# A change to a kernel

A Trainium2 kernel in raw Bass. Each change is traced through the code before it is run; then its result is given, and at the end why.

## The inputs

From the reference program:

~~~python
kernel_name = 'mk_cond_resid_d1_seqx_r4_2e2794'
_drawn_inputs = setup_inputs
def setup_inputs(seed: int=0):
    np.random.seed(seed)
    _w = jnp.asarray
    def _rec_inputs():
        import jax
        import jax.numpy as jnp
        _rk = jax.random.key(seed)
        x = 8.748e-05 + 1 * jax.random.normal(jax.random.fold_in(_rk, 1), (16, 256, 512), jnp.float32)
        _lenS = 256 - jax.random.randint(jax.random.fold_in(_rk, 7), (16,), 0, max(1, 256 // 4) + 1, jnp.int32)
        _lenS2 = 256 - jax.random.randint(jax.random.fold_in(_rk, 8), (16,), 0, max(1, 256 // 4) + 1, jnp.int32)
        cond_2048 = -9.80646e-05 + 1.00041 * jax.random.normal(jax.random.fold_in(_rk, 11), (16, 512), jnp.float32)
        return (x, cond_2048)
    x, cond_2048 = _rec_inputs()
    def _L0_cond_setup():
        import jax, jax.numpy as jnp
        import numpy as np
        DT = 0.01
        EPSILON = 0.08
        ALPHA = 0.7
        BETA = 0.8
        CLAMP = 20.0
        B, T, N = (64, 128, 512)
        def _derivative(q, p, drive, coupling, bias):
            i_couple = jnp.tanh(q) @ coupling.T
            dq = q - q ** 3 / 3.0 - p + drive + i_couple + bias
            dp = EPSILON * (q + ALPHA - BETA * p)
            return (dq, dp)
        def _rk4_step(q, p, drive, coupling, bias):
            dq1, dp1 = _derivative(q, p, drive, coupling, bias)
            dq2, dp2 = _derivative(q + 0.5 * DT * dq1, p + 0.5 * DT * dp1, drive, coupling, bias)
            dq3, dp3 = _derivative(q + 0.5 * DT * dq2, p + 0.5 * DT * dp2, drive, coupling, bias)
            dq4, dp4 = _derivative(q + DT * dq3, p + DT * dp3, drive, coupling, bias)
            q_next = q + DT / 6.0 * (dq1 + 2 * dq2 + 2 * dq3 + dq4)
            p_next = p + DT / 6.0 * (dp1 + 2 * dp2 + 2 * dp3 + dp4)
            q_next = jnp.clip(q_next, -CLAMP, CLAMP)
            p_next = jnp.clip(p_next, -CLAMP, CLAMP)
            return (q_next, p_next)
        key = jax.random.key(seed)
        k1, k2, k3, k4 = jax.random.split(key, 4)
        return {'q0': jax.random.normal(k1, (B, N), dtype=jnp.float32), 'p0': jax.random.normal(k2, (B, N), dtype=jnp.float32), 'input_drive_seq': jax.random.normal(k3, (B, T, N), dtype=jnp.float32), 'coupling': jax.random.normal(k4, (N, N), dtype=jnp.float32) * 0.01, 'bias': jnp.zeros((N,), dtype=jnp.float32)}
    _L0_cond_all = _L0_cond_setup()
    _L0_cond_in = {k: v for k, v in _L0_cond_all.items() if k in ('coupling', 'bias')}
    del _L0_cond_all
    return {'x': x, 'cond_2048': cond_2048, 'L0_cond_coupling': _L0_cond_in['coupling'], 'L0_cond_bias': _L0_cond_in['bias']}
def setup_inputs(seed=0):
    import zlib
    import numpy as np
    out = dict(_drawn_inputs(seed))
    spreads = {'L0_cond_bias': (0.0, 0.1)}
    factors = {}
    for name, (base, spread) in spreads.items():
        noise = np.random.default_rng([zlib.crc32(name.encode()), seed]).standard_normal(out[name].shape)
        drawn = base * np.exp(spread * noise) if base else spread * noise
        out[name] = jnp.asarray(drawn.astype(out[name].dtype))
    for name, factor in factors.items():
        out[name] = (out[name] * factor).astype(out[name].dtype)
    return out
~~~

## The kernel

This version passes the check below. Lines that stand in the diff are not repeated here, as marked.

~~~python
import concourse.bass as bass
from concourse import mybir
from contextlib import ExitStack
fp32 = mybir.dt.float32
fp16 = mybir.dt.float16
u32 = mybir.dt.uint32
ALU = mybir.AluOpType
ACT = mybir.ActivationFunctionType
# ... lines 9 to 17 stand in the diff
    J = N // P
    F = J * B
    K = 4
    CH = 4
    NCH = T // CH
    ROWS = B * CH
    SG = K * CH
    x_chunks = x.rearrange("b (c t) n -> c b t n", t=CH)
    out_chunks = out.rearrange("b (c t) (h jj n) -> c jj b t h n", t=CH, jj=2, n=P)
    ctx = ExitStack()
# ... lines 28 to 35 stand in the diff
        c_nat = sb("c_nat", [P, J, N])
        w_scaled = sb("w_scaled", [P, N])
        w_rest = sb("w_rest", [P, N])
        w_hi = sb("w_hi", [P, J, N], fp16)
        w_lo = sb("w_lo", [P, J, N], fp16)
# ... lines 41 to 48 stand in the diff
        x_nat = sb("x_nat", [ROWS, N])
        x_t = sb("x_t", [P, CH, F])
        x3 = sb("x3", [P, 3, F])
        drive3 = sb("drive3", [P, 3, F])
        y_t = sb("y_t", [P, F * CH])
        y_nat = sb("y_nat", [P, J // 2, P])
        q_in = sb("q_in", [P, K, F])
        q0 = sb("q0", [P, F])
        p_in = sb("p_in", [P, K, F])
# ... lines 58 to 64 stand in the diff
        base = sb("base", [P, K, F])
# ... lines 66 to 72 stand in the diff
        dq_twice = sb("dq_twice", [P, F])
# ... lines 74 to 99 stand in the diff
                body(i, False, False)
            body(NCH - 1, False, True)
        block = ctx.enter_context(nc.Block())
        @block.sync
        def _(sp):
            sp.dma_start(c_nat[:, :, :], coupling.rearrange("(j p) m -> p j m", p=P)).then_inc(coupling_in, 16)
            sp.dma_start(cond_nat[:, :], cond).then_inc(cond_in, 16)
            sp.dma_start(bias_nat[:, :], bias.rearrange("(j p) -> j p", p=P)).then_inc(bias_in, 16)
            sp.dma_start(x_nat[:, :], x_chunks[0]).then_inc(x_in, 16)
            def chunk(i, first, last):
                if not last:
                    sp.wait_ge(x_turned, i + 1)
                if not first:
                    store(i - 1)
                    sp.wait_ge(y_stored, 32 * i)
                if not last:
                    sp.dma_start(x_nat[:, :], x_chunks[i + 1]).then_inc(x_in, 16)
            def store(c):
                sp.wait_ge(y_out_ready, c + 1)
                for jj in range(2):
                    sp.dma_start(out_chunks[c, jj], y_nat[jj * ROWS:(jj + 1) * ROWS, :, :]).then_inc(y_stored, 16)
            over_chunks(sp, chunk)
            store(NCH - 1)
            sp.wait_ge(y_stored, 32 * NCH)
        @block.tensor
        def _(pe):
            pe.wait_ge(ident_ready, 1)
            pe.wait_ge(cond_in, 16)
            for j in range(J):
                pe.transpose(setup_ps[:, j * B:(j + 1) * B], cond_nat[:, j * P:(j + 1) * P], ident[0:B, 0:B])
            pe.wait_ge(bias_in, 16)
            pe.transpose(setup_ps[:, F:F + J], bias_nat[:, :], ident[0:J, 0:J]).then_inc(setup_turned, 1)
            pe.wait_ge(coupling_in, 16)
            for k in range(J):
                if k >= 2:
                    pe.wait_ge(weights_taken, k - 1)
                for j in range(J):
                    last = pe.transpose(wt_ps[k % 2][:, j * P:(j + 1) * P], c_nat[:, j, k * P:(k + 1) * P], ident[:, :])
                last.then_inc(weights_turned, 1)
            def turn_x(c):
                for j in range(J):
                    last = pe.transpose(x_ps[:, j * ROWS:(j + 1) * ROWS], x_nat[:, j * P:(j + 1) * P],
                                        ident[0:ROWS, 0:ROWS])
                last.then_inc(x_turned, 1)
            def turn_y(c):
                pe.wait_ge(y_done, CH * (c + 1))
                for h in range(J // 2):
                    last = pe.transpose(y_ps[:, h, :], y_t[:, h * P:(h + 1) * P], ident[:, :])
                last.then_inc(y_turned, 1)
# ... lines 149 to 197 stand in the diff
                        step = CH * i + s
                        tanh_parts(SG * i + K * s + k, k, step)
                        if k == 2 and not (last and s == CH - 1):
                            act.wait_ge(drive_ready, step + 1)
                            if s == CH - 1:
                                act.wait_ge(x_turned, i + 2)
                            take_x(step + 1, (s + 1) % CH)
                        if s == 0 and k == 3 and not first:
                            take_y(i - 1)
            def take_y(c):
                act.wait_ge(y_turned, c + 1)
# ... lines 209 to 215 stand in the diff
            pool.wait_ge(ident_zeroed, 1)
            nc.gpsimd.affine_select(out=ident[:, :], in_=ident[:, :], compare_op=ALU.not_equal, fill=1.0, base=0,
                                    pattern=[[-1, P]], channel_multiplier=1).then_inc(ident_ready, 1)
            pool.wait_ge(top_of_rows, 1)
            nc.gpsimd.partition_all_reduce(c_top[:, 3:4], c_top[:, 2:3], P, bass.bass_isa.ReduceOp.max).then_inc(top_of_all, 1)
            pool.wait_ge(bias_ready, 1)
            def add_bias(step):
                pool.wait_ge(x_next, step + 1)
# ... lines 224 to 256 stand in the diff
        def _(dve):
            links = [0]
            def link(ins):
                links[0] += 1
                ins.then_inc(setup_chain, 1)
                dve.wait_ge(setup_chain, links[0])
            dve.wait_ge(coupling_in, 16)
            link(dve.tensor_reduce(c_top[:, 0:1], c_nat[:, :, :], AX.XY, ALU.max))
            link(dve.tensor_reduce(c_top[:, 1:2], c_nat[:, :, :], AX.XY, ALU.min))
# ... lines 266 to 371 stand in the diff
                    for k in range(K):
                        n = SG * i + K * s + k
                        step = CH * i + s
                        close(n, k)
                        if k < K - 1:
                            ahead(n + 1, k + 1, step)
                        elif not (last and s == CH - 1):
                            ahead(n + 1, 0, step + 1)
            over_chunks(dve, chunk)
            clip_q(K * T)
_INS = ["x", "cond_2048", "L0_cond_coupling", "L0_cond_bias"]
def kernel(**inputs):
    import numpy as _np
    import concourse.bacc as _bacc
    from concourse import mybir as _mybir
    from concourse.bass_utils import run_bass_kernel_spmd as _run
    nc = _bacc.Bacc("TRN2", target_bir_lowering=False, num_devices=1)
    arrays, args = {}, []
    for name in _INS:
        a = _np.ascontiguousarray(inputs[name])
        arrays[f"in_{name}"] = a
        args.append(nc.dram_tensor(f"in_{name}", a.shape, _mybir.dt.from_np(a.dtype), kind="ExternalInput").ap())
    shape = tuple(inputs["x"].shape)
    args.append(nc.dram_tensor("out_0", shape, _mybir.dt.float32, kind="ExternalOutput").ap())
    build(nc, *args)
    r = _run(nc, [arrays], core_ids=[0])
    return r.results[0]["out_0"]
~~~

## The check

Each version is built for the chip and then run in the instruction-level simulator with its race detector on. The run must end, and the outputs must be finite and agree with the reference within bounds. A version can fail by a data race, a semaphore race, a deadlock, NaN or inf, wrong values, a read of memory that it has not written, or a refusal by the build. The simulator fills memory that was never written with NaN and refuses most reads of bytes that still belong to an earlier tile. The race detector takes semaphore waits and drains, with what follows from them, as order. Queue order serves between TensorE's matmuls and transposes, except in the row-tile case below; on another engine it does not order a compute instruction's write after an earlier compute instruction's read, whatever the distance. It also counts as data races, when nothing orders them, two engines on one PSUM bank and 32-partition quadrant, reads included; two matmuls from different row tiles of one tiling mode into one bank and quadrant; and two Pool instructions in which different Q7 cores both read or both write the same 16 partitions, the cores being counted from each operand's start partition. A wait on an engine's compute instruction covers its earlier compute instructions. Most reads of SBUF or PSUM bytes last written under another tensor's name are refused, padding included.

## Change 1, to the kernel above

~~~diff
--- before.py
+++ after.py
@@ -9,9 +9,9 @@
 AX = mybir.AxisListType
 DT, EPSILON, ALPHA, BETA, CLAMP = 0.01, 0.08, 0.7, 0.8, 20.0
 LO = 2048.0
-STEP_H = [0.5 * DT, 0.5 * DT, DT, DT / 6]
-SCALE_OF = [0, 0, 1, 2]
 H3 = [0.5 * DT, DT, DT / 6]
+H_OF = [0, 0, 1, 2]
+G_TIMES = [H3[m] / H3[0] for m in H_OF]
 def build(nc, x, cond, coupling, bias, out):
     B, T, N = x.shape
     P = 128
@@ -28,8 +28,14 @@
     with ctx:
         def sb(name, shape, dt=fp32):
             return ctx.enter_context(nc.sbuf_tensor(name, shape, dt))
-        def pb(name, shape):
-            return ctx.enter_context(nc.psum_tensor(name, shape, fp32))
+        def bank(name, *shape):
+            whole = ctx.enter_context(nc.psum_tensor(name, [P, 512], fp32))
+            size = 1
+            for n in shape:
+                size *= n
+            letters = "abc"[:len(shape)]
+            return whole[:, 0:size].rearrange(f"p ({' '.join(letters)}) -> p {' '.join(letters)}",
+                                              **dict(zip(letters, shape)))
         def sem(name):
             return ctx.enter_context(nc.semaphore(name))
         ident = sb("ident", [P, P])
@@ -41,8 +47,8 @@
         c_top = sb("c_top", [P, 4])
         inv_s = sb("inv_s", [P, 1])
         s_up = sb("s_up", [P, 1])
-        g_hi_scale = sb("g_hi_scale", [P, 3])
-        g_lo_scale = sb("g_lo_scale", [P, 3])
+        scales = sb("scales", [P, 4])
+        bounds = sb("bounds", [P, 2])
         cond_nat = sb("cond_nat", [B, N])
         bias_nat = sb("bias_nat", [J, P])
         bias3 = sb("bias3", [P, 3, F])
@@ -58,7 +64,8 @@
         p_new = sb("p_new", [P, F])
         t_hilo = sb("t_hilo", [P, J, 2, B], fp16)
         t_full = sb("t_full", [P, F])
-        t_hi_up = sb("t_hi_up", [P, F], fp16)
+        spare = sb("spare", [P, 1])
+        t_lo_top = sb("t_lo_top", [P, 2])
         q_sq = sb("q_sq", [P, F])
         cubic = sb("cubic", [P, F])
         q_drive3 = sb("q_drive3", [P, 3, F])
@@ -66,7 +73,7 @@
         pre = sb("pre", [P, K, F])
         part = sb("part", [P, F])
         leak = sb("leak", [P, K, F])
-        alpha2 = sb("alpha2", [P, 2, F])
+        alpha3 = sb("alpha3", [P, 3, F])
         p_off = sb("p_off", [P, 2, F])
         base_last = sb("base_last", [P, F])
         dq = sb("dq", [P, 3, F])
@@ -74,26 +81,32 @@
         dq_sum2 = sb("dq_sum2", [P, F])
         dq_sum = sb("dq_sum", [P, F])
         leak_twice = sb("leak_twice", [P, 2, F])
-        leak_sum = sb("leak_sum", [P, 3, F])
-        wt_ps = [pb("wt_ps0", [P, N]), pb("wt_ps1", [P, N])]
-        g_ps = pb("g_ps", [P, J, 2, B])
-        x_ps = pb("x_ps", [P, F * CH])
-        y_ps = pb("y_ps", [P, J // 2, P])
-        setup_ps = pb("setup_ps", [P, F + J])
+        leak_sum = sb("leak_sum", [P, 4, F])
+        q_true = sb("q_true", [P, F])
+        wt_ps = [bank("wt_ps0", N), bank("wt_ps1", N)]
+        g_ps = [bank("g_ps0", J // 2, 2, B), bank("g_ps1", J // 2, 2, B)]
+        x_ps = bank("x_ps", F * CH)
+        y_ps = bank("y_ps", J // 2, P)
+        setup_ps = bank("setup_ps", F + J)
         ident_zeroed, ident_ready = sem("ident_zeroed"), sem("ident_ready")
         coupling_in, cond_in, bias_in = sem("coupling_in"), sem("cond_in"), sem("bias_in")
         top_of_rows, top_of_all, setup_chain = sem("top_of_rows"), sem("top_of_all"), sem("setup_chain")
         weights_turned, weights_taken = sem("weights_turned"), sem("weights_taken")
-        setup_turned, bias_ready, p_start = sem("setup_turned"), sem("bias_ready"), sem("p_start")
+        setup_turned, bias_ready, scales_ready = sem("setup_turned"), sem("bias_ready"), sem("scales_ready")
         x_in, x_turned = sem("x_in"), sem("x_turned")
         y_turned, y_out_ready, y_stored = sem("y_turned"), sem("y_out_ready"), sem("y_stored")
         x_next, drive_ready, q_clipped, p_clipped = sem("x_next"), sem("drive_ready"), sem("q_clipped"), sem("p_clipped")
-        p_off_ready, y_done, pool_prev = sem("p_off_ready"), sem("y_done"), sem("pool_prev")
-        sums_ready, dq_doubled, leak_doubled, leak_sum_a = (sem("sums_ready"), sem("dq_doubled"), sem("leak_doubled"), sem("leak_sum_a"))
-        drives_added, step_sum, p_summed = sem("drives_added"), sem("step_sum"), sem("p_summed")
-        q_ready, leak_ready, th_hi, th_full = sem("q_ready"), sem("leak_ready"), sem("th_hi"), sem("th_full")
-        th_hi_up, th_lo, sq_ready, cubic_ready = sem("th_hi_up"), sem("th_lo"), sem("sq_ready"), sem("cubic_ready")
-        pre_ready, coupled, part_ready = sem("pre_ready"), sem("coupled"), sem("part_ready")
+        p_off_ready, q_drive_ready, q_unscaled = sem("p_off_ready"), sem("q_drive_ready"), sem("q_unscaled")
+        y_done, sum_chain, sums_ready = sem("y_done"), sem("sum_chain"), sem("sums_ready")
+        step_sum, p_summed = sem("step_sum"), sem("p_summed")
+        leak_ready, sq_ready, cubic_ready, pre_ready = (sem("leak_ready"), sem("sq_ready"), sem("cubic_ready"),
+                                                        sem("pre_ready"))
+        q_ready, th_hi, th_full, th_lo = ([sem(f"{name}{h}") for h in range(2)]
+                                          for name in ("q_ready", "th_hi", "th_full", "th_lo"))
+        coupled, part_ready = ([sem(f"{name}{h}") for h in range(2)] for name in ("coupled", "part_ready"))
+        HJ, HF = J // 2, F // 2
+        def half(t, h):
+            return t[:, h * HF:(h + 1) * HF].rearrange("p (j b) -> p j b", j=HJ)
         def over_chunks(eng, body):
             body(0, True, False)
             with eng.Fori(1, NCH - 1) as i:
@@ -149,49 +162,67 @@
             pe.wait_ge(x_in, 16)
             turn_x(0)
             pe.wait_ge(weights_taken, J)
+            def block_products(j, k, w, out_cols, t_cols, start=False, stop=False):
+                return pe.matmul(g_ps[j // HJ][:, j % HJ, out_cols, :], w[:, k, j * P:(j + 1) * P], t_hilo[:, k, t_cols, :],
+                                 start=start, stop=stop, skip_group_check=True)
             def couple(n):
-                pe.wait_ge(th_hi, n + 1)
-                for j in range(J):
-                    for k in range(J):
-                        pe.matmul(g_ps[:, j, 1, :], w_lo[:, k, j * P:(j + 1) * P], t_hilo[:, k, 0, :],
-                                  start=(j == 0 and k == 0), stop=False, skip_group_check=True)
-                pe.wait_ge(th_lo, n + 1)
-                for j in range(J):
-                    for k in range(J):
-                        last = pe.matmul(g_ps[:, j, :, :], w_hi[:, k, j * P:(j + 1) * P], t_hilo[:, k, :, :],
-                                         start=False, stop=(j == J - 1 and k == J - 1), skip_group_check=True)
-                last.then_inc(coupled, 1)
+                for h in range(2):
+                    pe.wait_ge(th_hi[h], n + 1)
+                    for j in range(J):
+                        for k in range(h * HJ, (h + 1) * HJ):
+                            block_products(j, k, w_lo, 1, 0, start=(j % HJ == 0 and k == 0))
+                for jh in range(2):
+                    for h in range(2):
+                        if jh == 0:
+                            pe.wait_ge(th_lo[h], n + 1)
+                        for j in range(jh * HJ, (jh + 1) * HJ):
+                            for k in range(h * HJ, (h + 1) * HJ):
+                                last = block_products(j, k, w_hi, slice(0, 2), slice(0, 2), stop=(k == J - 1))
+                    last.then_inc(coupled[jh], 1)
             def chunk(i, first, last):
                 for s in range(CH):
                     for k in range(K):
-                        if s == CH - 1 and k == 0 and not last:
+                        if s == CH - 1 and k == 1 and not last:
+                            pe.wait_ge(th_hi[0], SG * i + K * s + k + 1)
                             pe.wait_ge(x_in, 16 * (i + 2))
                         couple(SG * i + K * s + k)
                         if s == 0 and k == 2 and not first:
                             turn_y(i - 1)
-                        if s == CH - 1 and k == 0 and not last:
+                        if s == CH - 1 and k == 1 and not last:
                             turn_x(i + 1)
             over_chunks(pe, chunk)
             turn_y(NCH - 1)
         @block.scalar
         def _(act):
             act.preload_act_table(ACT.Tanh)
+            act.wait_ge(scales_ready, 1)
+            scale_regs = []
+            for m in range(4):
+                reg = act.alloc_register(f"scale{m}")
+                act.reg_load(reg, scales[0:1, m:m + 1].bitcast(u32))
+                scale_regs.append(reg)
+            one_over_s, s_h = scale_regs[0], scale_regs[1:]
             def take_x(step, s):
                 src = x_ps[:, s:F * CH:CH]
                 act.copy(x_t[:, s, :], src)
                 for m in range(3):
-                    last = act.mul(x3[:, m, :], src, H3[m])
+                    last = act.activation(x3[:, m, :], src, ACT.Copy, scale=s_h[m])
                 last.then_inc(x_next, 1)
             act.wait_ge(x_turned, 1)
             take_x(0, 0)
             def tanh_parts(n, k, step):
-                act.wait_ge(q_ready, n + 1)
-                q = q_in[:, k, :].rearrange("p (j b) -> p j b", j=J)
-                act.activation(t_hilo[:, :, 0, :], q, ACT.Tanh).then_inc(th_hi, 1)
-                act.activation(t_full[:, :], q_in[:, k, :], ACT.Tanh).then_inc(th_full, 1)
+                for h in range(2):
+                    act.wait_ge(q_ready[h], n + 1)
+                    act.activation(t_hilo[:, h * HJ:(h + 1) * HJ, 0, :], half(q_in[:, k, :], h), ACT.Tanh,
+                                   scale=one_over_s).then_inc(th_hi[h], 1)
+                    act.activation(t_full[:, h * HF:(h + 1) * HF], q_in[:, k, h * HF:(h + 1) * HF], ACT.Tanh,
+                                   scale=one_over_s).then_inc(th_full[h], 1)
                 if k == 0:
                     act.wait_ge(q_clipped, step + 1)
-                act.activation(q_sq[:, :], q0[:, :] if k == 0 else q_in[:, k, :], ACT.Square).then_inc(sq_ready, 1)
+                act.activation(q_sq[:, :], q0[:, :] if k == 0 else q_in[:, k, :], ACT.Square,
+                               scale=one_over_s).then_inc(sq_ready, 1)
+                if k == 0:
+                    act.activation(q_true[:, :], q0[:, :], ACT.Copy, scale=one_over_s).then_inc(q_unscaled, 1)
             def chunk(i, first, last):
                 for s in range(CH):
                     for k in range(K):
@@ -209,7 +240,10 @@
                 act.copy(y_nat[:, :, :], y_ps[:, :, :]).then_inc(y_out_ready, 1)
             over_chunks(act, chunk)
             act.wait_ge(y_stored, 32 * (NCH - 1))
+            act.wait_ge(q_clipped, T + 1)
+            act.activation(q_true[:, :], q0[:, :], ACT.Copy, scale=one_over_s).then_inc(q_unscaled, 1)
             take_y(NCH - 1)
+        LINKS = 10
         @block.gpsimd
         def _(pool):
             nc.gpsimd.memset(ident[:, :], 0.0).then_inc(ident_zeroed, 1)
@@ -224,33 +258,51 @@
                 pool.tensor_tensor(drive3[:, :, :], x3[:, :, :], bias3[:, :, :], ALU.add).then_inc(drive_ready, 1)
             add_bias(0)
             def finish_step(step, s):
-                pool.wait_ge(q_clipped, step + 2)
-                pool.tensor_tensor(y_t[:, s:F * CH:CH], q0[:, :], x_t[:, s, :], ALU.add).then_inc(y_done, 1)
+                pool.wait_ge(q_unscaled, step + 2)
+                pool.tensor_tensor(y_t[:, s:F * CH:CH], q_true[:, :], x_t[:, s, :], ALU.add).then_inc(y_done, 1)
             def chunk(i, first, last):
                 for s in range(CH):
                     step = CH * i + s
                     n = SG * i + K * s
+                    links = [0]
+                    def link(ins):
+                        links[0] += 1
+                        ins.then_inc(sum_chain, 1)
+                        return LINKS * step + links[0]
+                    def add(dst, a, b):
+                        return pool.tensor_tensor(dst, a, b, ALU.add)
                     pool.wait_ge(p_clipped, step + 1)
-                    pool.tensor_tensor(p_off[:, :, :], p_in[:, 0, :].unsqueeze(1).broadcast_to([P, 2, F]),
-                                       alpha2[:, :, :], ALU.add).then_inc(p_off_ready, 1)
+                    add(p_off[:, :, :], p_in[:, 0, :].unsqueeze(1).broadcast_to([P, 2, F]),
+                        alpha3[:, 0:2, :]).then_inc(p_off_ready, 1)
+                    pool.wait_ge(q_clipped, step + 1)
+                    pool.wait_ge(drive_ready, step + 1)
+                    add(q_drive3[:, :, :], drive3[:, :, :],
+                        q0[:, :].unsqueeze(1).broadcast_to([P, 3, F])).then_inc(q_drive_ready, 1)
+                    pool.wait_ge(leak_ready, n + 1)
+                    l0 = link(add(leak_sum[:, 0, :], leak[:, 0, :], alpha3[:, 2, :]))
                     if not (first and s == 0):
                         finish_step(step - 1, (s - 1) % CH)
                     pool.wait_ge(leak_ready, n + 2)
-                    pool.tensor_tensor(dq[:, 0, :], q_in[:, 1, :], q0[:, :], ALU.subtract)
-                    pool.tensor_tensor(leak_twice[:, 0, :], leak[:, 1, :], leak[:, 1, :], ALU.add).then_inc(leak_doubled, 1)
-                    pool.wait_ge(leak_doubled, 2 * step + 1)
-                    pool.tensor_tensor(leak_sum[:, 0, :], leak_twice[:, 0, :], leak[:, 0, :], ALU.add).then_inc(leak_sum_a, 1)
+                    d0 = link(pool.tensor_tensor(dq[:, 0, :], q_in[:, 1, :], q0[:, :], ALU.subtract))
+                    l1 = link(add(leak_twice[:, 0, :], leak[:, 1, :], leak[:, 1, :]))
+                    pool.wait_ge(sum_chain, l1)
+                    l2 = link(add(leak_sum[:, 1, :], leak_twice[:, 0, :], leak_sum[:, 0, :]))
                     pool.wait_ge(leak_ready, n + 3)
-                    pool.tensor_tensor(dq[:, 1, :], q_in[:, 2, :], q0[:, :], ALU.subtract).then_inc(dq_doubled, 1)
-                    pool.tensor_tensor(leak_twice[:, 1, :], leak[:, 2, :], leak[:, 2, :], ALU.add).then_inc(leak_doubled, 1)
-                    pool.wait_ge(dq_doubled, 2 * step + 1)
-                    pool.tensor_tensor(dq_twice[:, :], dq[:, 1, :], dq[:, 1, :], ALU.add).then_inc(dq_doubled, 1)
-                    pool.wait_ge(leak_doubled, 2 * step + 2)
-                    pool.tensor_tensor(leak_sum[:, 1, :], leak_twice[:, 1, :], leak_sum[:, 0, :], ALU.add)
-                    pool.wait_ge(dq_doubled, 2 * step + 2)
-                    pool.tensor_tensor(dq_sum2[:, :], dq_twice[:, :], dq[:, 0, :], ALU.add).then_inc(sums_ready, 1)
+                    d1 = link(pool.tensor_tensor(dq[:, 1, :], q_in[:, 2, :], q0[:, :], ALU.subtract))
+                    l3 = link(add(leak_twice[:, 1, :], leak[:, 2, :], leak[:, 2, :]))
+                    pool.wait_ge(sum_chain, l3)
+                    link(add(dq_twice[:, :], dq[:, 1, :], dq[:, 1, :]))
+                    d2 = link(add(leak_sum[:, 2, :], leak_twice[:, 1, :], leak_sum[:, 1, :]))
+                    pool.wait_ge(sum_chain, d2)
+                    link(add(dq_sum2[:, :], dq_twice[:, :], dq[:, 0, :]))
                     if not (last and s == CH - 1):
                         add_bias(step + 1)
+                    pool.wait_ge(leak_ready, n + 4)
+                    d3 = link(pool.tensor_tensor(dq[:, 2, :], q_in[:, 3, :], q0[:, :], ALU.subtract))
+                    add(leak_sum[:, 3, :], leak[:, 3, :], leak_sum[:, 2, :])
+                    pool.wait_ge(sum_chain, d3)
+                    add(dq_sum[:, :], dq_sum2[:, :], dq[:, 2, :]).then_inc(sums_ready, 1)
+                    assert links[0] == LINKS
             over_chunks(pool, chunk)
             finish_step(T - 1, CH - 1)
         @block.vector
@@ -266,106 +318,106 @@
             dve.scalar_tensor_tensor(c_top[:, 2:3], c_top[:, 1:2], -1.0, c_top[:, 0:1], ALU.mult,
                                      ALU.max).then_inc(top_of_rows, 1)
             dve.wait_ge(top_of_all, 1)
-            link(dve.tensor_scalar(inv_s[:, :], c_top[:, 3:4], 2.0 ** -100, None, ALU.max))
+            link(dve.tensor_scalar(inv_s[:, :], c_top[:, 3:4], H3[0], 2.0 ** -60, ALU.mult, ALU.max))
             link(dve.tensor_scalar(s_up[:, :].bitcast(u32), inv_s[:, :].bitcast(u32), 0x7F800000, None, ALU.bitwise_and))
             link(dve.tensor_scalar(inv_s[:, :], s_up[:, :], 2.0 ** -14, None, ALU.mult))
             link(dve.reciprocal(s_up[:, :], inv_s[:, :]))
             for m in range(3):
-                link(dve.tensor_scalar(g_hi_scale[:, m:m + 1], inv_s[:, :], H3[m], None, ALU.mult))
-                link(dve.tensor_scalar(g_lo_scale[:, m:m + 1], inv_s[:, :], H3[m] / LO, None, ALU.mult))
+                link(dve.tensor_scalar(scales[:, 1 + m:2 + m], s_up[:, :], H3[m], None, ALU.mult))
+            link(dve.tensor_scalar(bounds[:, 0:1], s_up[:, :], CLAMP, None, ALU.mult))
+            link(dve.tensor_scalar(bounds[:, 1:2], s_up[:, :], -CLAMP, None, ALU.mult))
+            dve.tensor_copy(scales[:, 0:1], inv_s[:, :]).then_inc(scales_ready, 1)
             dve.wait_ge(setup_turned, 1)
             for m in range(3):
                 bias_cols = setup_ps[:, F:F + J].unsqueeze(2).broadcast_to([P, J, B])
-                link(dve.tensor_scalar(bias3[:, m, :].rearrange("p (j b) -> p j b", j=J), bias_cols, H3[m], None, ALU.mult))
-            for m in range(2):
-                link(dve.memset(alpha2[:, m, :], H3[m] * EPSILON * ALPHA))
-            dve.tensor_copy(p_in[:, 0, :], setup_ps[:, 0:F]).then_inc(p_clipped, 1)
-            dve.tensor_copy(q_in[:, 0, :], setup_ps[:, 0:F]).then_inc(bias_ready, 1)
+                link(dve.tensor_scalar(bias3[:, m, :].rearrange("p (j b) -> p j b", j=J), bias_cols, scales[:, 1 + m:2 + m], None,
+                                       ALU.mult))
+            for m, a in enumerate((H3[0] * EPSILON * ALPHA, H3[1] * EPSILON * ALPHA, 6 * ALPHA)):
+                link(dve.memset(part[:, :], a))
+                link(dve.tensor_scalar(alpha3[:, m, :], part[:, :], s_up[:, 0:1], None, ALU.mult))
+            dve.tensor_scalar(p_in[:, 0, :], setup_ps[:, 0:F], s_up[:, 0:1], None, ALU.mult).then_inc(p_clipped, 1)
+            dve.tensor_scalar(q_in[:, 0, :], setup_ps[:, 0:F], s_up[:, 0:1], None, ALU.mult).then_inc(bias_ready, 1)
             for k in range(J):
                 dve.wait_ge(weights_turned, k + 1)
-                link(dve.tensor_scalar(w_scaled[:, :], wt_ps[k % 2][:, :], s_up[:, 0:1], None, ALU.mult))
+                link(dve.tensor_scalar(w_scaled[:, :], wt_ps[k % 2][:, :], H3[0], s_up[:, 0:1], ALU.mult, ALU.mult))
                 link(dve.tensor_copy(w_hi[:, k, :], w_scaled[:, :]))
                 link(dve.scalar_tensor_tensor(w_rest[:, :], w_hi[:, k, :], -1.0, w_scaled[:, :], ALU.mult, ALU.add))
                 dve.tensor_scalar(w_lo[:, k, :], w_rest[:, :], LO, None, ALU.mult).then_inc(weights_taken, 1)
                 dve.wait_ge(weights_taken, k + 1)
-            dve.sem_inc(q_ready, 1)
+            for h in range(2):
+                dve.sem_inc(q_ready[h], 1)
             def clip_q(n):
-                dve.wait_ge(q_ready, n + 1)
-                dve.tensor_scalar(q0[:, :], q_in[:, 0, :], CLAMP, -CLAMP, ALU.min, ALU.max).then_inc(q_clipped, 1)
-            def split_tanh(n):
-                dve.wait_ge(th_hi, n + 1)
-                dve.tensor_scalar(t_hi_up[:, :].rearrange("p (j b) -> p j b", j=J), t_hilo[:, :, 0, :], LO, None,
-                                  ALU.mult).then_inc(th_hi_up, 1)
-                dve.wait_ge(th_hi_up, n + 1)
-                dve.wait_ge(th_full, n + 1)
-                dve.scalar_tensor_tensor(t_hilo[:, :, 1, :], t_full[:, :].rearrange("p (j b) -> p j b", j=J), LO,
-                                         t_hi_up[:, :].rearrange("p (j b) -> p j b", j=J), ALU.mult,
-                                         ALU.subtract).then_inc(th_lo, 1)
+                dve.wait_ge(q_ready[1], n + 1)
+                dve.tensor_scalar(q0[:, :], q_in[:, 0, :], bounds[:, 0:1], bounds[:, 1:2], ALU.min,
+                                  ALU.max).then_inc(q_clipped, 1)
+            def split_tanh(h):
+                dve.tensor_tensor_reduce(t_hilo[:, h * HJ:(h + 1) * HJ, 1, :], half(t_full, h),
+                                         t_hilo[:, h * HJ:(h + 1) * HJ, 0, :], LO, 0.0, ALU.subtract, ALU.max,
+                                         t_lo_top[:, h:h + 1]).then_inc(th_lo[h], 1)
+            def take_leak(k, q):
+                dve.scalar_tensor_tensor(leak[:, k, :], p_in[:, k, :], -BETA, q, ALU.mult,
+                                         ALU.add).then_inc(leak_ready, 1)
+            def next_p(k):
+                return dve.scalar_tensor_tensor(p_in[:, k + 1, :], leak[:, k, :], H3[H_OF[k]] * EPSILON,
+                                                p_off[:, H_OF[k], :], ALU.mult, ALU.add)
+            def less_p(k):
+                dve.scalar_tensor_tensor(base[:, k, :], p_in[:, k, :], -H3[H_OF[k]], q_drive3[:, H_OF[k], :],
+                                         ALU.mult, ALU.add)
             def take_cubic(n, q):
                 dve.wait_ge(sq_ready, n + 1)
                 dve.scalar_tensor_tensor(cubic[:, :], q_sq[:, :], -3.0, q, ALU.add, ALU.mult).then_inc(cubic_ready, 1)
             def take_pre(k, base_k):
-                return dve.scalar_tensor_tensor(pre[:, k, :], cubic[:, :], -STEP_H[k] / 3.0, base_k, ALU.mult, ALU.add)
-            def take_leak(n, k, q):
-                return dve.scalar_tensor_tensor(leak[:, k, :], p_in[:, k, :], -BETA, q, ALU.mult, ALU.add).then_inc(leak_ready, 1)
-            def next_p(k):
-                return dve.scalar_tensor_tensor(p_in[:, k + 1, :], leak[:, k, :], STEP_H[k] * EPSILON,
-                                                p_off[:, SCALE_OF[k], :], ALU.mult, ALU.add)
-            def less_p(out_, k, m):
-                return dve.scalar_tensor_tensor(out_, p_in[:, k, :], -H3[m], q_drive3[:, m, :], ALU.mult, ALU.add)
+                dve.scalar_tensor_tensor(pre[:, k, :], cubic[:, :], -H3[H_OF[k]] / 3.0, base_k, ALU.mult,
+                                         ALU.add).then_inc(pre_ready, 1)
             def ahead(n, k, step):
+                q = q0[:, :] if k == 0 else q_in[:, k, :]
                 if k == 0:
                     clip_q(n)
+                dve.wait_ge(th_full[0], n + 1)
+                if k == 0:
                     dve.wait_ge(q_clipped, step + 1)
-                    dve.wait_ge(drive_ready, step + 1)
-                    q0_3 = q0[:, :].unsqueeze(1).broadcast_to([P, 3, F])
-                    dve.tensor_tensor(q_drive3[:, :, :], drive3[:, :, :], q0_3, ALU.add)
-                    take_leak(n, 0, q0[:, :])
-                    split_tanh(n)
-                    less_p(base[:, 0, :], 0, 0)
-                    dve.wait_ge(p_off_ready, step + 1)
-                    next_p(0)
-                    take_cubic(n, q0[:, :])
+                else:
+                    dve.wait_ge(q_ready[1], n + 1)
+                take_leak(k, q)
+                split_tanh(0)
+                dve.wait_ge(th_full[1], n + 1)
+                if k == 0:
+                    dve.memset(spare[:, :], 0.0)
+                else:
+                    less_p(k)
+                split_tanh(1)
+                if k == 0:
+                    dve.wait_ge(q_drive_ready, step + 1)
+                    less_p(0)
+                if k < K - 1:
+                    dve.wait_ge(leak_ready, n + 1)
+                    next_p(k)
+                    take_cubic(n, q)
                     dve.wait_ge(cubic_ready, n + 1)
-                    take_pre(0, base[:, 0, :]).then_inc(pre_ready, 1)
-                    less_p(base[:, 1, :], 1, 0)
-                elif k in (1, 2):
-                    dve.wait_ge(q_ready, n + 1)
-                    take_leak(n, k, q_in[:, k, :])
-                    split_tanh(n)
-                    next_p(k)
-                    take_cubic(n, q_in[:, k, :])
-                    dve.wait_ge(cubic_ready, n + 1)
-                    take_pre(k, base[:, k, :]).then_inc(pre_ready, 1)
-                    less_p(base[:, k + 1, :], k + 1, SCALE_OF[k + 1])
+                    take_pre(k, base[:, k, :])
                 else:
-                    dve.wait_ge(q_ready, n + 1)
-                    take_leak(n, 3, q_in[:, 3, :])
-                    dve.tensor_tensor(dq[:, 2, :], q_in[:, 3, :], q0[:, :], ALU.subtract)
-                    split_tanh(n)
+                    take_cubic(n, q)
                     dve.wait_ge(sums_ready, step + 1)
-                    dve.tensor_tensor(dq_sum[:, :], dq_sum2[:, :], dq[:, 2, :], ALU.add)
-                    dve.tensor_tensor(leak_sum[:, 2, :], leak[:, 3, :], leak_sum[:, 1, :], ALU.add).then_inc(drives_added, 1)
-                    take_cubic(n, q_in[:, 3, :])
-                    dve.wait_ge(cubic_ready, n + 1)
                     dve.scalar_tensor_tensor(base_last[:, :], dq_sum[:, :], 1.0 / 3.0, base[:, 3, :], ALU.mult,
                                              ALU.add).then_inc(step_sum, 1)
-                    dve.scalar_tensor_tensor(p_new[:, :], leak_sum[:, 2, :], DT * EPSILON / 6.0, p_off[:, 1, :],
+                    dve.scalar_tensor_tensor(p_new[:, :], leak_sum[:, 3, :], DT * EPSILON / 6.0, p_in[:, 0, :],
                                              ALU.mult, ALU.add).then_inc(p_summed, 1)
                     dve.wait_ge(step_sum, step + 1)
-                    take_pre(3, base_last[:, :]).then_inc(pre_ready, 1)
+                    take_pre(3, base_last[:, :])
                     dve.wait_ge(p_summed, step + 1)
-                    dve.tensor_scalar(p_in[:, 0, :], p_new[:, :], CLAMP, -CLAMP, ALU.min, ALU.max).then_inc(p_clipped, 1)
+                    dve.tensor_scalar(p_in[:, 0, :], p_new[:, :], bounds[:, 0:1], bounds[:, 1:2], ALU.min,
+                                      ALU.max).then_inc(p_clipped, 1)
             def close(n, k):
-                dve.wait_ge(pre_ready, n + 1)
-                dve.wait_ge(coupled, n + 1)
-                m = SCALE_OF[k]
-                v = lambda t: t.rearrange("p (j b) -> p j b", j=J)
-                dve.scalar_tensor_tensor(v(part[:, :]), g_ps[:, :, 1, :], g_lo_scale[:, m:m + 1], v(pre[:, k, :]),
-                                         ALU.mult, ALU.add).then_inc(part_ready, 1)
-                dve.wait_ge(part_ready, n + 1)
-                dve.scalar_tensor_tensor(v(q_in[:, (k + 1) % K, :]), g_ps[:, :, 0, :], g_hi_scale[:, m:m + 1],
-                                         v(part[:, :]), ALU.mult, ALU.add).then_inc(q_ready, 1)
+                for h in range(2):
+                    dve.wait_ge(coupled[h], n + 1)
+                    if h == 0:
+                        dve.wait_ge(pre_ready, n + 1)
+                    dve.scalar_tensor_tensor(half(part, h), g_ps[h][:, :, 1, :], G_TIMES[k] / LO,
+                                             half(pre[:, k, :], h), ALU.mult, ALU.add).then_inc(part_ready[h], 1)
+                for h in range(2):
+                    dve.wait_ge(part_ready[h], n + 1)
+                    dve.scalar_tensor_tensor(half(q_in[:, (k + 1) % K, :], h), g_ps[h][:, :, 0, :], G_TIMES[k],
+                                             half(part, h), ALU.mult, ALU.add).then_inc(q_ready[h], 1)
             ahead(0, 0, 0)
             def chunk(i, first, last):
                 for s in range(CH):
~~~

### Trace

1. The diff, in order.
 - Constants: `H3`, `H_OF` and `G_TIMES` replace the step tables.
 - `bank` gives each PSUM tensor a whole [128, 512] bank. `g_ps` becomes two banks, so seven in all (`wt_ps` 2, `g_ps` 2, `x_ps`, `y_ps`, `setup_ps`).
 - SBUF: `scales`, `bounds`, `spare`, `t_lo_top`, `alpha3`, `q_true` are new and `leak_sum` has 4 planes.
 - Semaphores: `q_ready`, `th_hi`, `th_full`, `th_lo`, `coupled`, `part_ready` become pairs; `q_unscaled`, `q_drive_ready`, `sum_chain`, `scales_ready` are new.
 - PE: `couple` is split over k halves and output halves; `turn_x` moves to k == 1.
 - ACT: register scales, half tanhs, `q_true`.
 - Pool: `q_drive3`, all leak and dq sums.
 - DVE: scaled state, `tensor_tensor_reduce` for the low part, new `ahead` and `close`.

2. Does the scaled arithmetic hold? `inv_s` is a power of two from top·H3[0], times 2^-14; `s_up` is its reciprocal S. Weights are coupling·H3[0]·S, below 2^15, which fits fp16. State, drive, bias, alpha and clamp all carry S; ACT takes S off through `one_over_s`. `G_TIMES` gives 1, 1, 2, 1/3, matching steps DT/2, DT/2, DT, DT/6. `dq_sum`/3 and `leak_sum` with 6·ALPHA give the RK4 sums. The values agree.

3. Who writes `scales` before ACT loads it? Columns 1 to 3 are linked, and column 0 carries `scales_ready`; ACT waits for 1. Closed by that wait.

4. Counts. `q_unscaled` rises once per step (T in all) and once after the loop, T + 1. `finish_step(T - 1)` waits for T + 1, met. `sum_chain`: l0, d0, l1, l2, d1, l3, dq_twice, d2, dq_sum2, d3 make 10 = LINKS, as the assertion needs. `q_ready[h]` starts at 1 by `sem_inc`, after the wait on `weights_taken` J that covers the `q_in[:, 0, :]` write. No cycle appears: at the end ACT waits on `y_stored` 32·(NCH-1), whose stores need only the earlier `take_y`.

5. `q_true`: is ACT's write at step s+1 ordered after Pool's read in `finish_step(s - 1)`? That read precedes `sums_ready` of step s, which DVE awaits before it produces `q_clipped` s+2, which ACT awaits. Ordered. The dropped wait on `p_off_ready` is replaced by `q_drive_ready`, a later Pool instruction.

6. `x3` and `drive3`: Pool reads `drive3` for `q_drive3`, then `add_bias(step + 1)` overwrites it. The waits on `sum_chain` between cover the read. `x3` is rewritten only after `drive_ready`.

7. `ahead` at k == 3: `less_p(3)` writes `base[:, 3, :]`, then `split_tanh(1)` and `take_cubic` run, DVE waits on `sums_ready`, and `base_last` reads `base[:, 3, :]`. Does a wait cover the write? `sums_ready` comes from Pool after `leak_ready` n+1, which `take_leak` raised before `less_p`. `sq_ready` depends on `q_ready` and not on `less_p`. No semaphore orders this pair; two DVE instructions stand between. The Trainium skill's VectorE page says DRAIN does not make a read after write safe, though one intervening operation removed the staleness it measured. This is a suspicion of a race, weaker if the detector credits distance.

8. `t_hilo`: ACT writes half 0 for n+1 after `q_ready[0]` = n+2. DVE raises that only after both waits `coupled[0]` and `coupled[1]`, which stand in the first loop of `close`. PE has finished all products of n by then. Ordered.

9. The two `g_ps` banks. With J = 4 and HJ = 2, j = 0, 1 go to `g_ps[0]` and j = 2, 3 to `g_ps[1]`. In `couple`, `for h in range(2): pe.wait_ge(th_hi[h], n + 1)` is followed by `for j in range(J)`. So at h = 0 PE writes both banks, `g_ps[1]` included, with only `th_hi[0]` awaited. Is DVE finished with `g_ps[1]` from the previous evaluation?

10. First trip: in `close(0, 0)` the second loop runs h = 0, reads `g_ps[0][:, :, 0, :]`, and raises `q_ready[0]` to 2. Then h = 1 waits `part_ready[1]`, reads `g_ps[1][:, :, 0, :]`, and raises `q_ready[1]` to 2. ACT in `tanh_parts(1, ...)` waits `q_ready[0]` ≥ 2, runs the first tanh on half 0 and raises `th_hi[0]` to 2. It awaits `q_ready[1]` only in its second half. PE in `couple(1)` waits `th_hi[0]` ≥ 2, then issues j = 0, k = 0, 1; j = 1; then j = 2, k = 0 with `start=True` into `g_ps[1]`.

11. Does another path order that write after the DVE read? The read's completion is marked by `q_ready[1]` = 2 alone, and that reaches PE through `th_hi[1]`, awaited only at h = 1, after the j = 2, 3 writes. The wait on `coupled[1]` precedes the read and is the wrong direction. The earlier `q_ready[0]` covers only DVE instructions up to half 0. The extra `th_hi[0]` wait at k == 1 adds nothing; at n = 1 of a middle chunk the shape is the same, as it is in the last chunk. The pair is unordered at every n.

12. The bytes: DVE reads plane 0, PE writes plane 1 of the same bank over all 128 partitions. Disjoint columns do not help: the Trainium skill's PSUM page states that TensorE writing while VectorE reads one bank and quadrant is a collision whatever the address, and asks for semaphore guards by bank × quadrant. The check counts it so too.

13. Remaining places. Within `couple`, `start` falls once per bank (j % 2 == 0, k == 0, low weights), and plane 0 of each bank finds clear bits, so it overwrites; sums are right. DVE reads `g_ps[0]` after `coupled[0]` while PE writes only `g_ps[1]`; closed. `tensor_tensor_reduce` gives (full − hi)·LO as intended, and its fp16 output lies in SBUF.

14. Weighing: the unordered write into `g_ps[1]` against DVE's second-half read arises on the first `couple(1)`, independent of timing in an order-based detector. The `base[:, 3, :]` pair comes later and is less sure. Values look right otherwise. The forecast is a data race on a PSUM bank.

Verdict before the run: it fails with a data race (chance of passing: 9 in 100).

### Result

The version failed with a data race.

~~~text
PsumBankConflict: PSUM bank conflict (core 0): PE WRITE(g_ps1) and the earlier DVE READ(g_ps1) both use PSUM bank 3, partitions 0-31, and nothing orders them: the earlier instruction is DVE instruction #55 and engine PE is only synchronized with DVE instructions through #54.
Prior Instruction I-2983 : DVE TensorScalarPtr wait:S[part_ready1]>=1 out=[dt.float32@q_in_set+96:[[256, 128], [1, 32]]] in=[dt.float32@g_ps1_set:[[512, 128], [32, 2], [1, 16]], 1, dt.float32@part_set+32:[[64, 128], [1, 32]]] op0=AluOpType.mult reverse0=False op1=AluOpType.add reverse1=False apply_transpose=False is_tensor_scalar_addr=False is_scalar_tensor_tensor=True is_tensor_tensor_scan=False negate_second_output=False  update:S[q_ready1]++1
Current Instruction I-173 :  PE Matmult out=[dt.float32@g_ps1_set+16:[[512, 128], [1, 16]]] in=[dt.float16@t_hilo_set:[[128, 128], [1, 16]], dt.float16@w_lo_set+256:[[2048, 128], [1, 128]]] start_tensor_calc=True stop_tensor_calc=False tile_size=(128, 128) tile_position=(0, 0) 
~~~

## Trying a fix

Steps 9 to 12 found it: I-173 is the `w_lo` product `start`ing `g_ps1`, bank 3. PE is synchronized through DVE #54, `q_ready[0]`; the conflicting read #55, I-2983, raises `q_ready1`. PE needs that count before j = 2. Step 7's `base[:, 3, :]` pair also gets a wait.

~~~diff
--- before.py
+++ after.py
@@ -170,4 +170,6 @@
                     pe.wait_ge(th_hi[h], n + 1)
                     for j in range(J):
+                        if h == 0 and j == HJ:
+                            pe.wait_ge(q_ready[1], n + 1)
                         for k in range(h * HJ, (h + 1) * HJ):
                             block_products(j, k, w_lo, 1, 0, start=(j % HJ == 0 and k == 0))
@@ -399,4 +401,5 @@
                     take_cubic(n, q)
                     dve.wait_ge(sums_ready, step + 1)
+                    dve.wait_ge(cubic_ready, n + 1)
                     dve.scalar_tensor_tensor(base_last[:, :], dq_sum[:, :], 1.0 / 3.0, base[:, 3, :], ALU.mult,
                                              ALU.add).then_inc(step_sum, 1)
~~~

`q_ready[1]` at n + 1 marks the second-half read of evaluation n - 1, and `sem_inc` supplies the first count, so no deadlock arises. Its next increment follows `coupled[1]`, hence the new PE wait. `cubic_ready` reaches n + 1 in `take_cubic`, after `less_p(3)`, and covers that write. The remaining risk is a fault hidden behind the first evaluations, such as the register scales or values; the counts recounted from the code show none. Chance of passing: 85 in 100.

The patched version passed the check.

The run confirms that `pe.wait_ge(q_ready[1], n + 1)` before j = 2 cures the bank race; the patched version was not run on a chip. It gives up starting those products during DVE's second-half read, an overlap that was itself the fault; the j = 0, 1 products may still run then. The `cubic_ready` wait does order the `base[:, 3, :]` pair, but no run tested it alone.

## Why change 1 failed

The check's bank and quadrant rule decides the case. The Trainium skill's PSUM page gives it for the chip too: an overlap raises `PSUM_COLLISION` and mostly returns wrong data to the reader. The missing order is a real hazard, though no chip run shows the two overlapping. Before the change, the single `q_ready` followed both reads of the one `g_ps`, and `th_hi` followed it.

The trace in hindsight. Steps 9 to 12 decided it and reached the reported pair.

Step 11 is false twice. "The pair is unordered at every n" is wrong for n = 0, since `couple(0)` has no earlier `close` read; the race starts at n = 1. "`q_ready[1]` = 2 alone" is wrong too: later DVE increments such as `th_lo[0]` also cover the read, but PE awaits that one only after the low-weight products.

Step 7's doubt about `base[:, 3, :]` stands on the code, but the failing run stopped earlier and does not show it.

To carry over. When one completion semaphore is split into halves and PSUM is split by output, check that a matmul loop released by the first half writes no bank and quadrant that the other engine may still be reading for the second half, or that it first waits for that read.
